# Layer-norm 1 statistics computed one sequence further ahead in the attention stage, with v-low work, the last loop trips and the first expert load rearranged to match

A Trainium2 kernel in raw Bass, reviewed for correctness before it was run.

## The reference

~~~python
import numpy as np
import jax
import jax.numpy as jnp
def _softmax(x, axis=-1):
    return jax.nn.softmax(x, axis=axis)
def _gelu(x):
    return jax.nn.gelu(x, approximate=True)
def _silu(x):
    return jax.nn.silu(x)
def _sigmoid(x):
    return jax.nn.sigmoid(x)
def _layernorm(x, axis=-1, eps=1e-05):
    m = jnp.mean(x, axis=axis, keepdims=True)
    v = jnp.var(x, axis=axis, keepdims=True)
    return (x - m) / jnp.sqrt(v + eps)
def _scatter_add(tgt, idx, src, axis=0):
    return tgt.at[idx].add(src)
def _segment_sum(src, seg, n):
    return jax.ops.segment_sum(src, seg, n)
kernel_name = 'mk_early_fusion_d1_tok_img768_r4_190a8d'
def setup_inputs(seed: int=0):
    np.random.seed(seed)
    _w = jnp.asarray
    def _rec_inputs():
        import jax
        import jax.numpy as jnp
        _rk = jax.random.key(seed)
        x = -0.00016672 + 0.999947 * jax.random.normal(jax.random.fold_in(_rk, 1), (32, 3, 96, 96), jnp.float32)
        txt = 0.00389224 + 1.14309 * jax.random.normal(jax.random.fold_in(_rk, 2), (32, 128, 192), jnp.float32)
        return (x, txt)
    x, txt = _rec_inputs()
    def _L0_tok_setup():
        import jax, jax.numpy as jnp
        import numpy as np
        P = 16
        def _patchify(x, p):
            B, C, H, W = x.shape
            gh, gw = (H // p, W // p)
            x = x.reshape(B, C, gh, p, gw, p)
            x = x.transpose(0, 2, 4, 1, 3, 5)
            return x.reshape(B, gh * gw, C * p * p)
        key = jax.random.key(seed)
        k1, k2, k3, k4, k5 = jax.random.split(key, 5)
        B, C, H, Wd = (64, 3, 96, 96)
        emb = 192
        L = H // P * (Wd // P)
        return {'x': jax.random.normal(k1, (B, C, H, Wd), dtype=jnp.float32), 'W': jax.random.normal(k2, (emb, C * P * P), dtype=jnp.float32) * 0.02, 'b': jax.random.normal(k3, (emb,), dtype=jnp.float32) * 0.02, 'cls_tok': jax.random.normal(k4, (1, 1, emb), dtype=jnp.float32), 'pos_emb': jax.random.normal(k5, (1, L + 1, emb), dtype=jnp.float32)}
    _L0_tok_all = _L0_tok_setup()
    _L0_tok_in = {k: v for k, v in _L0_tok_all.items() if k in ('W', 'b', 'cls_tok', 'pos_emb')}
    del _L0_tok_all
    def _L0_attn_setup():
        import jax, jax.numpy as jnp
        import numpy as np
        HIDDEN = 192
        HEADS = 8
        key = jax.random.key(seed)
        ks = jax.random.split(key, 5)
        b, n = (2, 256)
        x = jax.random.normal(ks[0], (b, n, HIDDEN), dtype=jnp.float32)
        W_qkv = jax.random.normal(ks[1], (HIDDEN, 3 * HIDDEN * HEADS), dtype=jnp.float32) * 0.02
        b_qkv = jnp.zeros((3 * HIDDEN * HEADS,), dtype=jnp.float32)
        W_proj = jax.random.normal(ks[2], (HEADS * HIDDEN, HIDDEN), dtype=jnp.float32) * 0.02
        b_proj = jnp.zeros((HIDDEN,), dtype=jnp.float32)
        return {'x': x, 'W_qkv': W_qkv, 'b_qkv': b_qkv, 'W_proj': W_proj, 'b_proj': b_proj}
    _L0_attn_all = _L0_attn_setup()
    _L0_attn_in = {k: v for k, v in _L0_attn_all.items() if k in ('W_qkv', 'b_qkv', 'W_proj', 'b_proj')}
    del _L0_attn_all
    def _L0_ffn_setup():
        import jax, jax.numpy as jnp
        import numpy as np
        import math
        B, S, D = (4, 1024, 192)
        E = 8
        TOP_K = 2
        H = 512
        CAP_F = 1.25
        EPS = 1e-06
        ALPHA = 1.0
        key = jax.random.key(seed)
        k0, k1, k2, k3 = jax.random.split(key, 4)
        x = jax.random.normal(k0, (B, S, D), jnp.float32)
        gate_w = jax.random.normal(k1, (E, D), jnp.float32) * 0.02
        w13 = jax.random.normal(k2, (E, 2 * H, D), jnp.float32) * 0.02
        w2 = jax.random.normal(k3, (E, D, H), jnp.float32) * 0.02
        norm_w = jnp.ones((E, D), jnp.float32)
        return {'x': x, 'gate_w': gate_w, 'w13': w13, 'w2': w2, 'norm_w': norm_w}
    _L0_ffn_all = _L0_ffn_setup()
    _L0_ffn_in = {k: v for k, v in _L0_ffn_all.items() if k in ('gate_w', 'w13', 'w2', 'norm_w')}
    del _L0_ffn_all
    return {'x': x, 'txt': txt, 'L0_tok_W': _L0_tok_in['W'], 'L0_tok_b': _L0_tok_in['b'], 'L0_tok_cls_tok': _L0_tok_in['cls_tok'], 'L0_tok_pos_emb': _L0_tok_in['pos_emb'], 'L0_attn_W_qkv': _L0_attn_in['W_qkv'], 'L0_attn_b_qkv': _L0_attn_in['b_qkv'], 'L0_attn_W_proj': _L0_attn_in['W_proj'], 'L0_attn_b_proj': _L0_attn_in['b_proj'], 'L0_ffn_gate_w': _L0_ffn_in['gate_w'], 'L0_ffn_w13': _L0_ffn_in['w13'], 'L0_ffn_w2': _L0_ffn_in['w2'], 'L0_ffn_norm_w': _L0_ffn_in['norm_w']}
def reference(x, txt, L0_tok_W, L0_tok_b, L0_tok_cls_tok, L0_tok_pos_emb, L0_attn_W_qkv, L0_attn_b_qkv, L0_attn_W_proj, L0_attn_b_proj, L0_ffn_gate_w, L0_ffn_w13, L0_ffn_w2, L0_ffn_norm_w):
    import jax
    import jax.numpy as jnp
    def _L0_tok_ref(x, W, b, cls_tok, pos_emb):
        import jax, jax.numpy as jnp
        import numpy as np
        P = 16
        def _patchify(x, p):
            B, C, H, W = x.shape
            gh, gw = (H // p, W // p)
            x = x.reshape(B, C, gh, p, gw, p)
            x = x.transpose(0, 2, 4, 1, 3, 5)
            return x.reshape(B, gh * gw, C * p * p)
        B = x.shape[0]
        patches = _patchify(x, P)
        emb = jnp.einsum('blk,ek->ble', patches, W) + b
        cls = jnp.broadcast_to(cls_tok, (B, 1, cls_tok.shape[-1]))
        emb = jnp.concatenate([cls, emb], axis=1)
        return emb + pos_emb
    def _L0_attn_ref(x, W_qkv, b_qkv, W_proj, b_proj):
        import jax, jax.numpy as jnp
        import numpy as np
        HIDDEN = 192
        HEADS = 8
        b, n, c = x.shape
        qkv = x @ W_qkv + b_qkv
        q, k, v = jnp.split(qkv, 3, axis=-1)
        q = q.reshape(b, HEADS, n, HIDDEN)
        k = k.reshape(b, HEADS, n, HIDDEN)
        v = v.reshape(b, HEADS, n, HIDDEN)
        energy = jnp.einsum('bhqd,bhkd->bhqk', q, k)
        scaling = jnp.float32(HIDDEN ** 0.5)
        attn = jax.nn.softmax(energy, axis=-1) / scaling
        out = jnp.einsum('bhal,bhlv->bhav', attn, v)
        out = out.reshape(b, n, HEADS * HIDDEN)
        return out @ W_proj + b_proj
    def _L0_ffn_ref(x, gate_w, w13, w2, norm_w):
        import jax, jax.numpy as jnp
        import numpy as np
        import math
        B, S, D = (4, 1024, 192)
        E = 8
        TOP_K = 2
        H = 512
        CAP_F = 1.25
        EPS = 1e-06
        ALPHA = 1.0
        Bx, Sx, Dx = x.shape
        N = Bx * Sx
        cap = int(math.ceil(CAP_F * TOP_K * N / E))
        xf = x.reshape(N, Dx)
        logits = xf.astype(jnp.float32) @ gate_w.T
        probs = jax.nn.softmax(logits, axis=-1)
        top_p, top_i = jax.lax.top_k(probs, TOP_K)
        w = top_p / jnp.sum(top_p, axis=-1, keepdims=True)
        flat_e = top_i.reshape(-1)
        onehot = jax.nn.one_hot(flat_e, E, dtype=jnp.int32)
        pos = jnp.take_along_axis(jnp.cumsum(onehot, axis=0) - 1, flat_e[:, None], axis=1)[:, 0]
        keep = pos < cap
        didx = flat_e * cap + jnp.minimum(pos, cap - 1)
        safe = jnp.where(keep, didx, E * cap)
        x_rep = jnp.repeat(xf, TOP_K, axis=0)
        buf = jnp.zeros((E * cap + 1, Dx), x.dtype).at[safe].set(x_rep)
        buf = buf[:-1].reshape(E, cap, Dx)
        z = 2.0 * buf
        z = z * jax.lax.rsqrt(jnp.mean(z * z, axis=-1, keepdims=True) + EPS)
        z = z * norm_w[:, None, :]
        gu = jnp.einsum('ecd,ehd->ech', z, w13)
        g, u = jnp.split(gu, 2, axis=-1)
        y = buf + ALPHA * jnp.einsum('ech,edh->ecd', jax.nn.silu(g) * u, w2)
        y_tok = y.reshape(E * cap, Dx)[didx]
        cw = (w.reshape(-1) * keep.astype(w.dtype)).astype(x.dtype)
        out = (cw[:, None] * y_tok).reshape(N, TOP_K, Dx).sum(axis=1)
        return out.reshape(Bx, Sx, Dx)
    h = _L0_tok_ref(x, L0_tok_W, L0_tok_b, L0_tok_cls_tok, L0_tok_pos_emb)
    h = jnp.concatenate([h, txt], axis=1)
    h = h + _L0_attn_ref(_layernorm(h, axis=-1), L0_attn_W_qkv, L0_attn_b_qkv, L0_attn_W_proj, L0_attn_b_proj)
    h = h + _L0_ffn_ref(_layernorm(h, axis=-1), L0_ffn_gate_w, L0_ffn_w13, L0_ffn_w2, L0_ffn_norm_w)
    return h
_drawn_inputs = setup_inputs
def setup_inputs(seed=0):
    import zlib
    import numpy as np
    out = dict(_drawn_inputs(seed))
    spreads = {'L0_attn_b_qkv': (0.0, 0.8), 'L0_attn_b_proj': (0.0, 0.1), 'L0_ffn_norm_w': (1.0, 0.6)}
    factors = {'L0_tok_b': 6.849,
     'L0_attn_W_qkv': 8.0,
     'L0_attn_W_proj': 8.0,
     'L0_ffn_gate_w': 8.0,
     'L0_ffn_w13': 8.0,
     'L0_ffn_w2': 8.0}
    for name, (base, spread) in spreads.items():
        noise = np.random.default_rng([zlib.crc32(name.encode()), seed]).standard_normal(out[name].shape)
        drawn = base * np.exp(spread * noise) if base else spread * noise
        out[name] = jnp.asarray(drawn.astype(out[name].dtype))
    for name, factor in factors.items():
        out[name] = (out[name] * factor).astype(out[name].dtype)
    return out
~~~

## The kernel before

This version passed the check below.

Parts that the change does not touch are left out, as marked.

~~~python
from contextlib import ExitStack
import concourse.bass as bass
from concourse import mybir
F32 = mybir.dt.float32
F32R = mybir.dt.float32r
I32 = mybir.dt.int32
ALU = mybir.AluOpType
ACT = mybir.ActivationFunctionType
AXIS = mybir.AxisListType
HEADS = 8
PATCH = 16
HIDDEN = 512
TOP_K = 2
TICKS = 64
CHUNKS = 4
TILES = 4
COUNT_STEP = 8
XT_STEP = 8
V_CHUNKS = ((0,), (1,), (2, 3))
LN_EPS = 1e-5
RMS_EPS = 1e-6
class Count:
# ... lines 23 to 28 left out
class Uses:
    WHO = {"q": "ad", "k": "ad", "zt": "a", "xt": "ad", "log": "d", "cnt": "d", "pv": "ad", "y": "d", "v": "a"}
# ... lines 31 to 55 left out
def build(nc, x, txt, tok_w, tok_b, cls_tok, pos_emb, w_qkv, b_qkv, w_proj, b_proj, gate_w, w13, w2, norm_w, out):
    B, C, IMG, _ = x.shape
    TXT, D = txt.shape[1:]
    GRID = IMG // PATCH
    IMG_T = GRID * GRID + 1
    S = IMG_T + TXT
    N = B * S
    E = gate_w.shape[0]
    CAP = -(-5 * TOP_K * N // (4 * E))
# ... lines 65 to 67 left out
    HALF = HEADS // 2
    assert HALF * S <= HEADS * T0
    SP = S + 1
    ROWS = S * HEADS
    W = HEADS * D
    ROW = D + 1 + E + 1
    TM = -(-CAP // (CHUNKS * TILES))
    TM += TM % 2
    SLOTS = CHUNKS * TILES * TM
    CN = TILES * TM
    HT = HIDDEN // 128
    ADDED = 16 * TILES * CHUNKS // 2
    KP = C * PATCH * PATCH
    KT = KP // 128
    SEQS = min(B, 16)
    RT = B // SEQS
    IR = SEQS * GRID
    PY = PATCH * IMG
    LAST = B - 1
    GB = 5
    uses = Uses(GB)
    images_rows = nc.dram_tensor("images_rows", (B, IMG_T, D), F32, kind="Internal").ap()
    v_rows = nc.dram_tensor("v_rows", (ROWS, D), F32, kind="Internal").ap()
    slot_rows = nc.dram_tensor("slot_rows", (E * SLOTS + 4 * T0, ROW), F32, kind="Internal").ap()
    persistent = ExitStack()
    with persistent:
        def sb(name, shape, dt=F32, at=None):
            return (at or persistent).enter_context(nc.sbuf_tensor(name, shape, dt))
        def sem(name):
            return persistent.enter_context(nc.semaphore(name))
        bank = [persistent.enter_context(nc.psum_tensor(f"bank{n}", [128, 512], F32)) for n in range(8)]
# ... lines 99 to 297 left out
        def load_tokens(eng, dst, b, signal):
            eng.dma_start(dst[0:IMG_T, 0, :], images_rows[b]).then_inc(signal, 16)
            eng.dma_start(dst[IMG_T:T0, 0, :], txt[b, 0:T0 - IMG_T, :]).then_inc(signal, 16)
            eng.dma_start(dst[0:T1, 1, :], txt[b, T0 - IMG_T:TXT, :]).then_inc(signal, 16)
        def position(part, turn, name, e=None):
            seq = [n for n in uses.lists[part] if e is None or e in uses.who(n)]
            c = uses.count(e)
            begin = {"before": 0, "after": None}.get(part, c.start(turn))
            if part == "after":
                begin = c.start(LAST) + uses.size("last", e)
            return begin + (seq.index(name) + 1)
        def part_of(turn):
            if not isinstance(turn, int):
                return "mid"
            return "first" if turn == 0 else "last" if turn == LAST else "mid"
        def ring_bank(part, name):
            begin = {"before": 0, "first": uses.size("before")}.get(part)
# ... lines 315 to 319 left out
        def carried(eng, row, carrier):
            cell = 1
            def wait(signal, value):
                nonlocal cell
                eng.wait_ge(signal, value)
                if not isinstance(value, int):
                    at = TICKS * row + cell
                    carrier(tick[0:1, at:at + 1])
                    cell += 1
            return wait
        def step_counter(eng, signal, wait=None):
            class Steps:
                start, n = 0, 0
                def turn(self, start):
                    self.start, self.n = start, 0
                def __call__(self, ins, carry=False):
                    self.n += 1
                    ins.then_inc(signal, 1)
                    (wait if wait and carry else eng.wait_ge)(signal, self.start + self.n)
            return Steps()
        @block.sync
        def _(sp):
# ... lines 342 to 399 left out
            sp.dma_start(proj_bias[:], b_proj.rearrange("(a d) -> a d", a=1).to_broadcast([T0, D])).then_inc(const_loaded, 16)
            with nc.allow_non_contiguous_dma(reason="few small columns"):
                gate_cols = gate_w.rearrange("e d -> d e")
                sp.dma_start(gate_t[:, 0, :], gate_cols[0:128, :]).then_inc(const_loaded, 16)
# ... lines 404 to 415 left out
            def store_v(b, turn, part, t):
                for n in range(4 * t, 4 * t + 4):
                    sp.wait_ge(ring_act, position(part, turn, ("v", n), "a"))
                    m = T1 if t else T0
                    sp.dma_start(v_chunk(n), v_out[0:m, n % 4, :]).then_inc(v_stored[n % 4], 16)
            def load_v(b, t):
                for stored in v_stored:
                    sp.wait_ge(stored, b * 32 + 16 * (t + 1))
                heads = v_rows.rearrange("(h s) d -> s h d", h=HEADS)[:, HALF * t:HALF * t + HALF, :]
                dst = v_l[:, HALF * t:HALF * t + HALF].bitcast(F32)
                sp.dma_start(dst[:, :, 0, :], heads[0:T0]).then_inc(v_loaded[t], 16)
                sp.dma_start(dst[0:T1, :, 1, :], heads[T0:S]).then_inc(v_loaded[t], 16)
            def double_q(turn, part):
                sp.wait_ge(ring_dve, position(part, turn, ("q", 3), "d"))
                sp.dma_start(q_h[64:128, 1, 0:ROWS].bitcast(F32), q_h[0:64, 1, 0:ROWS].bitcast(F32)).then_inc(q_doubled, 16)
            def next_h(i):
                sp.wait_ge(x_ready, 2 * i)
                load_tokens(sp, h_in, i, h_loaded)
            def turn(i, part, two_follow=True):
                if part != "first":
                    sp.wait_ge(h_mid_ready, i)
                load_v(i, 1)
                load_tokens(sp, h_res, i, res_loaded)
                if part != "last":
                    for loaded in v_loaded:
                        sp.wait_ge(loaded, i * 32 + 32)
                    store_v(i + 1, i, part, 0)
                    sp.wait_ge(ring_full, position(part, i, ("pv", HALF - 1)))
                    load_v(i + 1, 0)
                    if two_follow:
                        next_h(i + 2)
                sp.wait_ge(h_mid_ready, i + 1)
                sp.dma_start(out[bass.ds(i * S, T0), :], h_mid[:, 0, :]).then_inc(h_mid_stored, 16)
                sp.dma_start(out[bass.ds(i * S + T0, T1), :], h_mid[0:T1, 1, :]).then_inc(h_mid_stored, 16)
                if part != "last":
                    double_q(i, part)
                    store_v(i + 1, i, part, 1)
            sp.wait_ge(stage1_done, 4)
            sp.wait_ge(pads_ready, 2)
            load_tokens(sp, h_in, 0, h_loaded)
            store_v(0, 0, "before", 0)
            load_v(0, 0)
            store_v(0, 0, "before", 1)
            double_q(0, "before")
            next_h(1)
            def load_expert(e):
                rows = w13[e].rearrange("(t p) d -> p t d", p=128)
                sp.dma_start(up_raw[:, :, 0:D], rows).then_inc(ew_loaded, 16)
                sp.dma_start(up_raw[:, :, D:], rows[:, :, 128:D]).then_inc(ew_loaded, 16)
                sp.dma_start(down_raw[:, 0, :], w2[e, 0:128, :]).then_inc(ew_loaded, 16)
                sp.dma_start(down_raw[0:D1, 1, :], w2[e, 128:D, :]).then_inc(ew_loaded, 16)
            def load_z(e, chunks):
                for c in chunks:
                    src = slot_rows[bass.ds(e * SLOTS + c * CN, CN), :].rearrange("(t p) d -> p t d", p=TM)
                    sp.dma_start(zs_in[:, c, :, :], src).then_inc(z_loaded[c], 16)
            turn(0, "first")
            with sp.Fori(1, LAST - 1) as i:
                turn(i, "mid")
            turn(LAST - 1, "mid", two_follow=False)
            sp.wait_ge(ring_full, position("mid", LAST - 1, ("v", 7)))
            load_expert(0)
            turn(LAST, "last")
            sp.wait_ge(rows_scattered, 64 * B)
            sp.wait_ge(h_mid_stored, 32 * B)
            sp.wait_ge(stage2_done, 4)
            load_z(0, range(CHUNKS))
            def turn3(e):
                sp.wait_ge(ew_full, e * 6 + 6)
                load_expert(e + 1)
                for c in range(CHUNKS):
                    sp.wait_ge(y_ready, e * CHUNKS + (c + 1))
                    sp.wait_ge(tokens_read, e * CHUNKS + (c + 1))
                    load_z(e + 1, [c])
            turn3(0)
            with sp.Fori(1, E - 1) as e:
                turn3(e)
            for added in y_added:
                sp.wait_ge(added, ADDED * E)
        @block.gpsimd
        def _(pool):
            wait = carried(pool, 0, lambda to: nc.gpsimd.tensor_tensor(to, tick[0:1, 0:1], tick[0:1, 0:1], ALU.add))
            step = step_counter(pool, pool_step, wait)
            nc.gpsimd.memset(ident[:], 0.0).then_inc(const_made, 1)
            nc.gpsimd.memset(earlier[:], 1.0).then_inc(const_made, 1)
            nc.gpsimd.memset(real[:], 1.0).then_inc(const_made, 1)
            nc.gpsimd.memset(tick[:], 0.0).then_inc(const_made, 1)
            nc.gpsimd.memset(empty_row[:], 0.0).then_inc(const_made, 1)
            pool.wait_ge(const_made, 5)
            nc.gpsimd.affine_select(out=ident[:], in_=ident[:], compare_op=ALU.not_equal, fill=1.0, base=0,
                                    pattern=[[-1, 128]], channel_multiplier=1).then_inc(const_ready, 1)
# ... lines 506 to 511 left out
            nc.gpsimd.iota(expert_no[:], pattern=[[0, 2], [1, E]], base=-E, channel_multiplier=0,
                           allow_small_or_imprecise_dtypes=True).then_inc(const_ready, 1)
            nc.gpsimd.iota(slot_base[:], pattern=[[0, 2], [SLOTS, E]], base=0, channel_multiplier=0,
                           allow_small_or_imprecise_dtypes=True).then_inc(const_ready, 1)
            nc.gpsimd.iota(dump_row[:], pattern=[[2 * T0, 2], [T0, TOP_K]], base=E * SLOTS, channel_multiplier=1,
                           allow_small_or_imprecise_dtypes=True).then_inc(const_ready, 1)
            nc.gpsimd.iota(tile_first[:], pattern=[[TILES * TM, CHUNKS], [TM, TILES]], base=0, channel_multiplier=0,
                           allow_small_or_imprecise_dtypes=True).then_inc(const_ready, 1)
            nc.gpsimd.iota(empty_row[:, D:D + 1], pattern=[[0, 1]], base=N, channel_multiplier=1,
                           allow_small_or_imprecise_dtypes=True).then_inc(const_ready, 1)
            pool.wait_ge(const_ready, 10)
            nc.gpsimd.tensor_copy(earlier_r[:], earlier[:]).then_inc(const_ready, 1)
            pool.wait_ge(emb_stored, 16 * (B + 1))
            pool.wait_ge(bias_placed, 32)
            pool.engine_nop().then_inc(stage1_done, 1)
            pool.wait_ge(stage1_done, 4)
            for e in range(E):
                dst = slot_rows[e * SLOTS:(e + 1) * SLOTS, :].rearrange("(t p) d -> p t d", p=TM)
                pool.dma_start(dst, empty_row[:].unsqueeze(1).to_broadcast([TM, CHUNKS * TILES, ROW])).then_inc(slots_cleared, 16)
            pool.dma_start(out[N:N + SLOTS, :].rearrange("(t p) d -> p t d", p=TM),
                           empty_row[:, 0:D].unsqueeze(1).to_broadcast([TM, CHUNKS * TILES, D])).then_inc(slots_cleared, 16)
            def rs_start(which):
                v, y, t, u = (rs[:, which, k, :] for k in range(4))
                step(nc.gpsimd.tensor_scalar(v, mean_var[:, which, :, 1], LN_EPS, None, ALU.add))
                step(nc.gpsimd.tensor_tensor(y, v, minus_half[0:T0, 0:2], ALU.pow))
            def rs_polish(which):
                v, y, t, u = (rs[:, which, k, :] for k in range(4))
                step(nc.gpsimd.tensor_tensor(t, y, y, ALU.mult))
                step(nc.gpsimd.tensor_tensor(t, t, v, ALU.mult), carry=True)
                step(nc.gpsimd.tensor_scalar(u, t, -0.5, 1.5, ALU.mult, ALU.add))
                return nc.gpsimd.tensor_tensor(y, y, u, ALU.mult)
            def v_low(b, g):
                pool.wait_ge(v_high, b * HALF + (g // 2 + 1))
                nc.gpsimd.tensor_tensor(v_l[:, g], v_l[:, g].bitcast(F32), v_h[:, g].bitcast(F32), ALU.subtract).then_inc(v_ready, 1)
            def ln1_start(b):
                wait(ln1_stats, b + 1)
                nc.gpsimd.tensor_scalar(neg_mean[:], mean_var[:, 0, :, 0], -1.0, 0.0, ALU.mult, ALU.add)
                rs_start(0)
            def ln1_apply(t):
                m, r = neg_mean[:, t:t + 1], rs[:, 0, 1, t:t + 1]
                nc.gpsimd.tensor_scalar(x_norm[:, t, 0:D], h_in[:, t, :], m, r, ALU.add, ALU.mult)
                nc.gpsimd.tensor_scalar(x_norm[:, t, D:], h_in[:, t, 128:D], m, r, ALU.add, ALU.mult).then_inc(x_ready, 1)
            def rms_scale(b):
# ... lines 555 to 558 left out
                step(nc.gpsimd.tensor_tensor(t, y, y, ALU.mult))
                step(nc.gpsimd.tensor_tensor(t, t, v, ALU.mult), carry=True)
                step(nc.gpsimd.tensor_scalar(u, t, -1.0, 3.0, ALU.mult, ALU.add))
                step(nc.gpsimd.tensor_tensor(z_row[:, :, ROW - 1], y, u, ALU.mult), carry=True)
            def rank(b, first):
                pool.wait_ge(counts_ready, b + 1)
                pos_, keep, val = rt[:, 8], rt[:, 9], rt[:, 10]
                step(nc.gpsimd.tensor_tensor(pos_, counts[:, 0:2, :], base[:].unsqueeze(1).to_broadcast([T0, 2, E]), ALU.add))
                step(nc.gpsimd.tensor_tensor(base[:], base[:], counts[:, 2, :], ALU.add), carry=True)
                step(nc.gpsimd.tensor_scalar(keep, pos_, float(CAP), None, ALU.is_lt))
                step(nc.gpsimd.tensor_tensor(val, pos_, slot_base[:], ALU.add))
# ... lines 570 to 574 left out
                    step(nc.gpsimd.tensor_tensor(a, a, dump, ALU.add))
                    last = nc.gpsimd.tensor_tensor(slot_of[:, :, k, :], a, rt[:, 4 + k], ALU.mult)
                    if k == 0:
                        step(last)
                last.then_inc(slots_ranked, 1)
            def scatter(b):
                wait(slots_ready, b + 1)
                for t in range(2):
                    m = T1 if t else T0
                    for k in range(TOP_K):
                        pool.indirect_dma_start(
                            out=slot_rows, out_offset=bass.IndirectOffsetOnAxis(ap=slot_i[0:m, t, k:k + 1], axis=0),
                            in_=z_row[0:m, t, :], in_offset=None).then_inc(rows_scattered, 16)
            def residual(b):
                pool.wait_ge(res_loaded, b * 48 + 48)
                nc.gpsimd.tensor_tensor(h_res[:], h_res[:], proj_bias[:].unsqueeze(1).to_broadcast([T0, 2, D]),
                                        ALU.add).then_inc(res_biased, 1)
            def normed(g, i):
                pool.wait_ge(inv_ready, i * HEADS + (g + 1))
                p = probs[:, g % 3, :, 0:S]
                nc.gpsimd.tensor_tensor(p, p, row_inv[:, g, :].unsqueeze(2).to_broadcast([T0, 2, S]), ALU.mult).then_inc(probs_ready, 1)
            def turn(i, part, start):
                step.turn(start)
                for g in range(HEADS):
                    normed(g, i)
                    if part != "last":
                        if g == 2:
                            ln1_start(i + 1)
                        if g == 3:
                            step(rs_polish(0))
                        if g in (5, 6):
                            ln1_apply(g - 5)
                    if g in (4, 6):
                        v_low(i, HALF + (g - HALF) // 2)
                for g in (6, 7):
                    v_low(i, g)
                if part != "first":
                    rank(i - 1, False)
                residual(i)
                if part != "first":
                    scatter(i - 1)
                wait(ln2_stats, i + 1)
                rs_start(1)
                rs_polish(1).then_inc(ln2_rs, 1)
                if part != "last":
                    for g in range(HALF):
                        v_low(i + 1, g)
                rms_scale(i)
                return step.n
            pads = [q_h[:, :, ROWS:], q_l[:, ROWS:], q_l1[:, ROWS:], k_h[:, ROWS:], k_l[:, ROWS:], k_hl[:, ROWS:],
                    xt_h[:], xt_l[:], xt_l1[0:64, :], h_in[:], h_res[:], base[:], z_row[:]]
            for p in pads:
                step(nc.gpsimd.memset(p.bitcast(F32) if p.dtype == F32R else p, 0.0))
            step(nc.gpsimd.memset(xt_l1[64:128, :].bitcast(F32), 1.0))
            nc.gpsimd.iota(z_row[:, :, D:D + 1], pattern=[[T0, 2], [0, 1]], base=-S, channel_multiplier=1,
                           allow_small_or_imprecise_dtypes=True).then_inc(pads_ready, 1)
            wait(pads_ready, 2)
            at = step.n
            step.turn(at)
            ln1_start(0)
            step(rs_polish(0))
            for t in range(2):
                ln1_apply(t)
            for g in range(HALF):
                v_low(0, g)
            at += step.n
            n0 = turn(0, "first", at)
            pool.wait_ge(slots_cleared, 16 * (E + 1))
            n_mid = n0 + 11
            with pool.Fori(1, LAST) as i:
                assert turn(i, "mid", (i - 1) * n_mid + (at + n0)) == n_mid, step.n - n0
            at = at + n0 + (LAST - 1) * n_mid
            at += turn(LAST, "last", at)
            step.turn(at)
            rank(LAST, False)
            scatter(LAST)
            at += step.n
            wait(rows_scattered, 64 * B)
            pool.engine_nop().then_inc(stage2_done, 1)
            wait(stage2_done, 4)
            def act_lows(e, c, h):
                pool.wait_ge(act_high, e * CHUNKS * HT + (c * HT + h + 1))
                nc.gpsimd.tensor_tensor(act_l[:, c % 2, h, :], act[:, c % 2, h, :], act_h[:, c % 2, h, :].bitcast(F32),
                                        ALU.subtract).then_inc(act_low, 1)
            def add_rows(e, c, first):
                if c == 0 and not first:
                    for added in y_added:
                        wait(added, e * ADDED)
                wait(tokens_read, e * CHUNKS + (c + 1))
                wait(y_ready, e * CHUNKS + (c + 1))
                for t in range(TILES):
                    pool.indirect_dma_start(
                        out=out, out_offset=bass.IndirectOffsetOnAxis(ap=token_i[:, c, t:t + 1], axis=0),
                        in_=y_out[:, c % 2, t, :], in_offset=None, compute_op=ALU.add).then_inc(y_added[c % 2], 16)
            def turn3(e, first):
# ... lines 670 to 674 left out
                add_rows(e, CHUNKS - 1, first)
            turn3(0, True)
            with pool.Fori(1, E) as e:
                turn3(e, False)
        @block.scalar
        def _(a):
# ... lines 681 to 719 left out
            def use(part, i, name):
                a.wait_ge(ring_full, position(part, i, name))
                return ring_bank(part, name)
            def qk_high(i, part, kind, n):
# ... lines 724 to 734 left out
            def v_evac(i, part, b, n):
                src = use(part, i, ("v", n))
                m = T1 if n // 4 else T0
                if not (part == "before" and n < 4):
                    a.wait_ge(v_stored[n % 4], b * 32 + 16 * (n // 4))
                nc.scalar.activation(v_out[0:m, n % 4, :], src[0:m, 0:2 * D], ACT.Copy, scale=float(D) ** -0.5).then_inc(ring_act, 1)
# ... lines 741 to 880 left out
        def _(v):
# ... lines 882 to 943 left out
            def use(part, i, name):
                e = uses.who(name)
                if "a" in e:
                    v.wait_ge(ring_act, position(part, i, name, "a"))
                else:
                    v.wait_ge(ring_full, position(part, i, name))
                return ring_bank(part, name)
            def qk_low(i, part, kind, n):
# ... lines 952 to 963 left out
            def stat(which, src, b, signal):
                alone[which].turn(b)
                for t in range(2):
                    ins = nc.vector.bn_stats(stats[:, which, t, :], src[:, t, :])
                    if t:
                        alone[which](ins, carry=True)
                for t in range(2):
                    last = nc.vector.bn_aggr(mean_var[:, which, t, :], stats[:, which, t, :])
                last.then_inc(signal, 1)
            def apply(dst, src, which, t):
                return nc.vector.tensor_scalar(dst, src, mean_var[:, which, t, 0:1], rs[:, which, 1, t:t + 1],
                                               ALU.subtract, ALU.mult)
            def ln1_stat(b):
                v.wait_ge(h_loaded, b * 48 + 48)
                stat(0, h_in, b, ln1_stats)
# ... lines 979 to 1018 left out
            def route_counts(part, i, b):
                src = use(part, i, ("cnt", 0))[0:T0, 0:3 * E].rearrange("p (t e) -> p t e", t=3)
                nc.vector.tensor_copy(counts[:], src).then_inc(ring_dve, 1)
                v.wait_ge(ring_dve, position(part, i, ("cnt", 0), "d"))
                nc.vector.memset(r1[:, 5], 0.0).then_inc(counts_ready, 1)
            def route_slots(b):
# ... lines 1025 to 1028 left out
            def maxes(i, g):
                v.wait_ge(scores_full, i * HEADS + (g + 1))
                src = score_bank[g % 2][0:T0, 0:2 * SP].rearrange("p (t s) -> p t s", t=2)
                nc.vector.tensor_reduce(neg_max[:, g, :].unsqueeze(2), src[:, :, 0:S], AXIS.X, ALU.max, negate=True).then_inc(max_ready, 1)
            def invs(i, g):
                v.wait_ge(exp_done, i * HEADS + (g + 1))
# ... lines 1035 to 1045 left out
            def y_evac(i, part):
                v.wait_ge(res_biased, i + 1)
                if part != "first":
                    v.wait_ge(h_mid_stored, i * 32)
                for t in range(2):
                    src = use(part, i, ("y", t))
                    m = T1 if t else T0
                    nc.vector.tensor_tensor(h_mid[0:m, t, :], src[0:m, 0:D], h_res[0:m, t, :], ALU.add).then_inc(ring_dve, 1)
                v.wait_ge(ring_dve, position(part, i, ("y", 1), "d"))
                nc.vector.memset(r1[:, 5], 0.0).then_inc(h_mid_ready, 1)
            def ln2_apply(i, part):
                v.wait_ge(ln2_rs, i + 1)
                if part != "first":
                    v.wait_ge(rows_scattered, i * 64)
                for t in range(2):
                    last = apply(z_row[:, t, 0:D], h_mid[:, t, :], 1, t)
                last.then_inc(z_ready, 1)
                v.wait_ge(z_ready, i + 1)
                for t in range(2):
                    z = z_row[:, t, 0:D]
                    ins = nc.vector.tensor_tensor_reduce(square[:], z, z, 1.0, 0.0, ALU.mult, ALU.add, rms[:, 0, t:t + 1])
                    if t == 0:
                        step(ins)
                ins.then_inc(z_squares, 1)
            def turn(i, part, start):
                step.turn(start)
                nxt = part != "last"
                for s in range(2, HEADS + 3):
                    if s < HEADS:
                        maxes(i, s)
                    if 3 <= s <= HEADS:
                        invs(i, s - 1)
                    if 4 <= s <= HEADS:
                        o_low(i, part, s - 4)
                    if s - 2 < HEADS:
                        probs_t_l(i, s - 2)
                    if s == 2 and nxt:
                        ln1_stat(i + 1)
                    if part != "first":
                        if s == 3:
                            choose_expert(1)
                        if s == 5:
                            choose_weights()
                        if s == COUNT_STEP:
                            route_counts(part, i, i - 1)
                    if s == XT_STEP and nxt:
                        xt_low(i, part)
                    if s >= HEADS:
                        o_low(i, part, s - 3)
                if part != "first":
                    route_slots(i - 1)
                y_evac(i, part)
                stat(1, h_mid, i, ln2_stats)
                if nxt:
                    for n in range(2):
                        qk_low(i, part, "q", n)
                ln2_apply(i, part)
                if nxt:
                    for n in range(2, 4):
                        qk_low(i, part, "q", n)
                    for n in range(4):
                        qk_low(i, part, "k", n)
                route_logits(part, i, i)
                choose_likelihood(i)
                if nxt:
                    maxes(i + 1, 0)
                    maxes(i + 1, 1)
                    invs(i + 1, 0)
                choose_expert(0)
                if nxt:
                    invs(i + 1, 1)
                return step.n
            step(nc.vector.memset(probs[:], 0.0))
            nc.vector.memset(v_l[:].bitcast(F32), 0.0).then_inc(pads_ready, 1)
            v.wait_ge(pads_ready, 2)
            nc.vector.memset(logits[:], 0.0)
            step(nc.vector.memset(h_mid[:], 0.0))
            at = step.n
            step.turn(at)
            ln1_stat(0)
            at += step.n
            xt_low(0, "before")
            for kind in "qk":
                for n in range(4):
                    qk_low(0, "before", kind, n)
            for g in range(2):
                maxes(0, g)
            for g in range(2):
                invs(0, g)
            n0 = turn(0, "first", at)
            n_mid = n0 + 9
            with v.Fori(1, LAST) as i:
                got = turn(i, "mid", (i - 1) * n_mid + (at + n0))
                assert got == n_mid, got - n0
            at = at + n0 + (LAST - 1) * n_mid
            at += turn(LAST, "last", at)
            step.turn(at)
            choose_expert(1)
            choose_weights()
            route_counts("after", 0, LAST)
            route_slots(LAST)
            at += step.n
            def up_low(e, u):
                v.wait_ge(ew_high, e * 6 + (u + 1))
                src = bank[u][:].rearrange("p (r k d) -> p r k d", r=2, k=2)
                w = up_w[:, 2 * u:2 * u + 2]
                nc.vector.tensor_tensor(up_l[:, 2 * u:2 * u + 2, :], src[:, :, 0], w[:, :, 0].bitcast(F32), ALU.subtract)
                nc.vector.tensor_tensor(w[64:128, :, 1], src[64:128, :, 1], w[64:128, :, 1].bitcast(F32), ALU.subtract).then_inc(ew_low, 1)
            def down_low(e, u):
                v.wait_ge(ew_high, e * 6 + (u + 5))
                hs = slice(2 * u, 2 * u + 2)
                nc.vector.tensor_tensor(down_l[:, hs, :], bank[4 + u][:, 0:2 * D].rearrange("p (h d) -> p h d", h=2),
                                        down_h[:, hs, :].bitcast(F32), ALU.subtract).then_inc(ew_low, 1)
            for u in range(4):
                up_low(0, u)
            for u in range(2):
                down_low(0, u)
# ... lines 1163 to 1165 left out
            def z_scale(e, c):
                v.wait_ge(z_loaded[c], e * 16 + 16)
                if not (isinstance(e, int) and e == 0 and c < 2):
                    v.wait_ge(zt_full, e * CHUNKS + (c - 1))
                for t in range(TILES):
# ... lines 1171 to 1173 left out
                last.then_inc(z_scaled, 1)
                if not (isinstance(e, int) and e == 0):
                    v.wait_ge(y_added[c % 2], e * ADDED - (64 if c < 2 else 0))
                number = zs_in[:, c, :, D]
# ... lines 1178 to 1192 left out
            def y_rows(e, c, first):
                v.wait_ge(z_weighted, e * CHUNKS + (c + 1))
                if not (first and c < 2):
                    v.wait_ge(y_added[c % 2], e * ADDED + 16 * TILES * (c // 2))
                for u in range(2):
# ... lines 1198 to 1232 left out
            zt_l(0, 0)
            turn3(0, True, True)
            with v.Fori(1, E - 1) as e:
                turn3(e, False, True)
            turn3(E - 1, False, False)
        @block.tensor
        def _(pe):
# ... lines 1240 to 1316 left out
            def qk(i, part, kind, n):
                dst = use(part, i, (kind, n))
                first = (0 if kind == "q" else W) + 2 * n * D
                for k in range(3):
                    cols = slice(first + 128 * k, first + 128 * k + 128)
                    last = passes(dst[:, k * SP:(k + 1) * SP], turned(products(x_side(), w_side(cols))))
                last.then_inc(ring_full, 1)
            def xt(i, part, b):
                dst = use(part, i, ("xt", 0))
                pe.wait_ge(x_ready, 2 * b + 2)
                for t in range(2):
                    m = T1 if t else T0
                    for k in range(2):
                        last = nc.tensor.transpose(dst[:, k * S + t * T0:k * S + t * T0 + m],
                                                   x_norm[0:m, t, 128 * k:128 * k + 128], ident[0:m, 0:m])
                last.then_inc(ring_full, 1)
            def v_product(i, part, n):
                dst = use(part, i, ("v", n))
                if n == 0:
                    pe.wait_ge(ring_dve, position(part, i, ("xt", 0), "d"))
                t, c = n // 4, n % 4
                m = T1 if t else T0
                cols = slice(2 * W + c * 2 * D, 2 * W + (c + 1) * 2 * D)
                passes(dst[0:m, 0:2 * D], products(x_side(t), w_side(cols))).then_inc(ring_full, 1)
            def zt(part, i, b):
                dst = use(part, i, ("zt", 0))
                pe.wait_ge(z_ready, b + 1)
                for t in range(2):
                    m = T1 if t else T0
                    nc.tensor.transpose(dst[:, t * T0:t * T0 + m], z_row[0:m, t, 0:128], ident[0:m, 0:m])
                    last = nc.tensor.transpose(dst[0:D1, S + t * T0:S + t * T0 + m], z_row[0:m, t, 128:D], ident[0:m, 0:m])
                last.then_inc(ring_full, 1)
            def gate(part, i, b):
                dst = use(part, i, ("log", 0))
                pe.wait_ge(ring_act, position(part, i, ("zt", 0), "a"))
                for t in range(2):
                    m = T1 if t else T0
                    cols = slice(t * T0, t * T0 + m)
                    last = passes(dst[0:m, t * E:(t + 1) * E], [(z_t[:, 0, cols], gate_t[:, 0, :]), (z_t[0:D1, 1, cols], gate_t[0:D1, 1, :])])
                last.then_inc(ring_full, 1)
            def counting(part, i, b):
                dst = use(part, i, ("cnt", 0))
# ... lines 1359 to 1361 left out
                passes(dst[0:T0, E:2 * E], [(ones_r[:], m0), (earlier_r[:], m1)])
                passes(dst[0:T0, 2 * E:3 * E], [(ones_r[:], m0), (ones_r[:], m1)]).then_inc(ring_full, 1)
            def scores(i, g):
                if g < 2:
# ... lines 1366 to 1386 left out
            def pv(i, part, g):
# ... lines 1388 to 1390 left out
                for d0, d1, col in ((0, 128, 0), (128, D, SP)):
# ... lines 1392 to 1396 left out
                    last = passes(dst[0:d1 - d0, col:col + SP], pairs)
                last.then_inc(ring_full, 1)
            def project(i, part):
                pe.wait_ge(ring_dve, position(part, i, ("pv", HEADS - 1), "d"))
                for t in range(2):
                    dst = use(part, i, ("y", t))
                    m = T1 if t else T0
                    pairs = []
                    for j in range(HEADS):
# ... lines 1406 to 1408 left out
                        pairs += [(oh, wp_h[:, j, :]), (oh, wp_l[:, j, :]), (ol, wp_h[:, j, :]),
                                  (ohh, wp_hl[:, j, :]), (ol1, wp_hl[0:64, j, :])]
                    passes(dst[0:m, 0:D], pairs).then_inc(ring_full, 1)
            def turn(i, part):
                nxt = part != "last"
# ... lines 1414 to 1436 left out
                if nxt:
                    v_product(i, part, 5)
                    pe.wait_ge(q_doubled, i * 16 + 32)
                    pe.wait_ge(ring_dve, position(part, i, ("k", 3), "d"))
                    for g in range(2):
                        scores(i + 1, g)
# ... lines 1443 to 1449 left out
            pe.wait_ge(q_doubled, 16)
            pe.wait_ge(ring_dve, position("before", 0, ("k", 3), "d"))
            for g in range(2):
                scores(0, g)
# ... lines 1454 to 1464 left out
            def down_turn(e, u):
# ... lines 1466 to 1469 left out
                last.then_inc(ew_full, 1)
            pe.wait_ge(ring_dve, position("after", LAST, ("cnt", 0), "d"))
            pe.wait_ge(ring_act, uses.count("a").start(LAST) + uses.size("last", "a"))
            pe.wait_ge(ew_loaded, 64)
            for u in range(4):
# ... lines 1475 to 1547 left out
_INS = ["x", "txt", "L0_tok_W", "L0_tok_b", "L0_tok_cls_tok", "L0_tok_pos_emb", "L0_attn_W_qkv", "L0_attn_b_qkv",
# ... lines 1549 to 1553 left out
def kernel(**inputs):
# ... lines 1555 to 1559 left out
    for name in _INS:
        a = np.ascontiguousarray(inputs[name])
        arrays[f"in_{name}"] = a
        args.append(nc.dram_tensor(f"in_{name}", a.shape, mybir.dt.from_np(a.dtype), kind="ExternalInput").ap())
# ... lines 1564 to 1567 left out
    out = nc.dram_tensor("out_rows", (rows, width), F32, kind="ExternalOutput").ap()
# ... lines 1569 to 1572 left out
~~~

## The change

The mean, variance and reciprocal square root of the first layer norm are prepared in the turn before they are needed. VectorE computes the statistics of sequence i+2 late in turn i, GpSimd finishes them at the end of that turn, and turn i+1 only applies them after heads 2 and 3. The freed GpSimd slots take the v-low subtractions one per head. Turn LAST-1 is unrolled on both engines because nothing follows by two, and the first expert's weights load after the last V load.

~~~diff
--- before.py
+++ after.py
@@ -434,8 +434,11 @@
             def turn(i, part, two_follow=True):
                 if part != "first":
                     sp.wait_ge(h_mid_ready, i)
                 load_v(i, 1)
+                if part == "last":
+                    sp.wait_ge(ring_full, position("mid", LAST - 1, ("v", 7)))
+                    load_expert(0)
                 load_tokens(sp, h_res, i, res_loaded)
                 if part != "last":
                     for loaded in v_loaded:
                         sp.wait_ge(loaded, i * 32 + 32)
@@ -471,11 +474,9 @@
             turn(0, "first")
             with sp.Fori(1, LAST - 1) as i:
                 turn(i, "mid")
             turn(LAST - 1, "mid", two_follow=False)
-            sp.wait_ge(ring_full, position("mid", LAST - 1, ("v", 7)))
-            load_expert(0)
-            turn(LAST, "last")
+            turn(LAST, "last", two_follow=False)
             sp.wait_ge(rows_scattered, 64 * B)
             sp.wait_ge(h_mid_stored, 32 * B)
             sp.wait_ge(stage2_done, 4)
             load_z(0, range(CHUNKS))
@@ -592,23 +593,16 @@
             def normed(g, i):
                 pool.wait_ge(inv_ready, i * HEADS + (g + 1))
                 p = probs[:, g % 3, :, 0:S]
                 nc.gpsimd.tensor_tensor(p, p, row_inv[:, g, :].unsqueeze(2).to_broadcast([T0, 2, S]), ALU.mult).then_inc(probs_ready, 1)
-            def turn(i, part, start):
+            def turn(i, part, start, two_follow=True):
                 step.turn(start)
                 for g in range(HEADS):
                     normed(g, i)
-                    if part != "last":
-                        if g == 2:
-                            ln1_start(i + 1)
-                        if g == 3:
-                            step(rs_polish(0))
-                        if g in (5, 6):
-                            ln1_apply(g - 5)
-                    if g in (4, 6):
-                        v_low(i, HALF + (g - HALF) // 2)
-                for g in (6, 7):
-                    v_low(i, g)
+                    if g in (2, 3) and part != "last":
+                        ln1_apply(g - 2)
+                    if g in (4, 5, 6, 7):
+                        v_low(i, g)
                 if part != "first":
                     rank(i - 1, False)
                 residual(i)
                 if part != "first":
@@ -619,8 +613,11 @@
                 if part != "last":
                     for g in range(HALF):
                         v_low(i + 1, g)
                 rms_scale(i)
+                if two_follow:
+                    ln1_start(i + 2)
+                    step(rs_polish(0))
                 return step.n
             pads = [q_h[:, :, ROWS:], q_l[:, ROWS:], q_l1[:, ROWS:], k_h[:, ROWS:], k_l[:, ROWS:], k_hl[:, ROWS:],
                     xt_h[:], xt_l[:], xt_l1[0:64, :], h_in[:], h_res[:], base[:], z_row[:]]
             for p in pads:
@@ -636,16 +633,19 @@
             for t in range(2):
                 ln1_apply(t)
             for g in range(HALF):
                 v_low(0, g)
+            ln1_start(1)
+            step(rs_polish(0))
             at += step.n
             n0 = turn(0, "first", at)
             pool.wait_ge(slots_cleared, 16 * (E + 1))
             n_mid = n0 + 11
-            with pool.Fori(1, LAST) as i:
+            with pool.Fori(1, LAST - 1) as i:
                 assert turn(i, "mid", (i - 1) * n_mid + (at + n0)) == n_mid, step.n - n0
-            at = at + n0 + (LAST - 1) * n_mid
-            at += turn(LAST, "last", at)
+            at = at + n0 + (LAST - 2) * n_mid
+            at += turn(LAST - 1, "mid", at, two_follow=False)
+            at += turn(LAST, "last", at, two_follow=False)
             step.turn(at)
             rank(LAST, False)
             scatter(LAST)
             at += step.n
@@ -1066,9 +1066,9 @@
                     ins = nc.vector.tensor_tensor_reduce(square[:], z, z, 1.0, 0.0, ALU.mult, ALU.add, rms[:, 0, t:t + 1])
                     if t == 0:
                         step(ins)
                 ins.then_inc(z_squares, 1)
-            def turn(i, part, start):
+            def turn(i, part, start, two_follow=True):
                 step.turn(start)
                 nxt = part != "last"
                 for s in range(2, HEADS + 3):
                     if s < HEADS:
@@ -1078,10 +1078,8 @@
                     if 4 <= s <= HEADS:
                         o_low(i, part, s - 4)
                     if s - 2 < HEADS:
                         probs_t_l(i, s - 2)
-                    if s == 2 and nxt:
-                        ln1_stat(i + 1)
                     if part != "first":
                         if s == 3:
                             choose_expert(1)
                         if s == 5:
@@ -1102,8 +1100,10 @@
                 ln2_apply(i, part)
                 if nxt:
                     for n in range(2, 4):
                         qk_low(i, part, "q", n)
+                    if two_follow:
+                        ln1_stat(i + 2)
                     for n in range(4):
                         qk_low(i, part, "k", n)
                 route_logits(part, i, i)
                 choose_likelihood(i)
@@ -1127,19 +1127,20 @@
             xt_low(0, "before")
             for kind in "qk":
                 for n in range(4):
                     qk_low(0, "before", kind, n)
+            ln1_stat(1)
             for g in range(2):
                 maxes(0, g)
             for g in range(2):
                 invs(0, g)
             n0 = turn(0, "first", at)
             n_mid = n0 + 9
-            with v.Fori(1, LAST) as i:
-                got = turn(i, "mid", (i - 1) * n_mid + (at + n0))
-                assert got == n_mid, got - n0
-            at = at + n0 + (LAST - 1) * n_mid
-            at += turn(LAST, "last", at)
+            with v.Fori(1, LAST - 1) as i:
+                assert turn(i, "mid", (i - 1) * n_mid + (at + n0)) == n_mid, step.n - n0
+            at = at + n0 + (LAST - 2) * n_mid
+            at += turn(LAST - 1, "mid", at, two_follow=False)
+            at += turn(LAST, "last", at, two_follow=False)
             step.turn(at)
             choose_expert(1)
             choose_weights()
             route_counts("after", 0, LAST)
~~~

## The check

The check is the build for the chip, then a run in the instruction-level simulator with its race detector on. The run must end, and the outputs must be finite and agree with the reference within bounds. The ways it can end:

A. it passes
B. a data race: two accesses to the same memory (SBUF, PSUM or DRAM) that nothing orders, a PSUM bank conflict among them
C. a semaphore race: a wait that different increments can meet, or an increment or clear that is not ordered with a wait and can change what the wait sees
D. deadlock or hang: instructions wait on each other for ever, whether the build finds the cycle, the simulator stops, or the run times out
E. NaN or inf turns up in an output or on the way
F. wrong values: finite, but they differ from the reference by more than the check allows
G. a read of memory that was never written or still holds another tile's data, or an access out of bounds
H. the build refuses the kernel: no space, an operand or instruction that the hardware rules do not allow, or a check of the builder such as low-precision accumulation
I. the chip stops the program with an error

## The review, before the run

**Coverage of sequences.** `ln1_stat(0)` and `ln1_stat(1)` run before the turns. Turns 0..LAST-2 run `ln1_stat(i + 2)`, which gives 2..LAST. GpSimd matches with `ln1_start(0)`, `ln1_start(1)`, then `ln1_start(i + 2)`. `ln1_apply` in turn i serves i+1, so `x_ready` reaches 2(i+2) in turn i, the value `next_h(i + 2)` waits for.

**h_in.** The load of i+2 follows `sp.wait_ge(x_ready, 2 * i)`. That wait follows both readers of the old rows: `ln1_apply(i+1)`, and before it `ln1_stat(i+1)` through `ln1_stats`. `h_loaded` at 48 per sequence never has two loads in flight.

**mean_var, stats, neg_mean, rs[0].** VectorE overwrites `mean_var[:, 0]` for i+2 only after `h_loaded`. That chain runs back through sync and `x_ready` to GpSimd having consumed i+1. `ln1_start(i+2)` overwrites `neg_mean` and `rs` after the same chain. This also covers the prologue, where only `v_low` lies between `ln1_apply(0)` and `ln1_start(1)`. `step(rs_polish(0))` waits before any later `ln1_apply`.

**x_norm.** It is now written after `normed(2, i)` instead of after `normed(5, i)`. `inv_ready` ≥ 8i+3 implies exp and scores of sequence i. TensorE issues those after `xt` of sequence i, its last reader. Safe.

**Step counts.**
- The layer-norm 1 part is still 2+3+1 = 6 steps per ordinary GpSimd turn, and `rank` still makes mid differ from first by 11.
- The loop now covers 1..LAST-2, and the base `at + n0 + (LAST - 2) * n_mid` agrees.
- Turn LAST-1 returns six fewer steps and `at +=` uses the real number.
- On VectorE the statistics use `alone[0]`, so the difference of 9 holds.
- `tick` cells are consumed once per traced loop, in the same number.

**Deadlock in the prologue.** VectorE waits for h(1) before `maxes(0, g)`. Sync reaches `next_h(1)` after the v 4..7 stores and `double_q`. These need q low, already done, and ScalarE's v evacuations. TensorE waits `q_doubled` before `scores(0, g)`, so those evacuations already had to precede any exp. No cycle.

**Deadlock in a turn.** VectorE now stops between q 3 and k 0 for h(i+2). Sync issues that load before `sp.wait_ge(h_mid_ready, i + 1)`. It needs v 0..3 evacuated, `pv` 3 full and `x_ready`. The first needs `xt_low` at step 8, earlier in VectorE's order. It holds if v 0..3 precede the k products in the ring. `V_CHUNKS` beside `XT_STEP` suggests steps 8 to 10, but the list is not shown.

**Least trusted place.** `v_low(i, 6)` now stands before `normed(7, i)` and needs `v_high` ≥ 4i+4. If ScalarE made that last pair only after work on head 7's probabilities, the two would wait on each other. `load_v(i, 1)` fills heads 4..7 together at the start of the turn. So the pair is likely ready before `normed(7, i)`. Order and count of `v_ready` are unchanged.

**Loop end.** The GpSimd body now ends in a plain register wait instead of a carried one. Elsewhere the carry seems to protect a following `tensor_scalar` or DMA. The next compute here is `normed(0)`, a `tensor_tensor`. The old code already followed `step(rs_polish(0))` with the plain wait of `normed(4)`.

**load_expert(0).** It keeps its `("v", 7)` wait and is issued strictly later on the same queue. `load_v(LAST, 1)` already needs that product stored, so nothing new blocks. The function is defined before `turn` is called.

**Unrolled turn LAST-1.** `position("mid", LAST - 1, ...)` with an integer was already used on sync. TensorE and ScalarE semaphore values are absolute, so their loops may stay longer.

**Numerics.** The same arithmetic runs on the same data.

Chances: A 85, B 3, C 2, D 6, E 0.5, F 1, G 0.5, H 2, I 0.

Forecast: A

## The result

The version passed the check.

## Which parts matter

Each of these was run through the same check:

- the change without its part at lines 438 to 477 (from `load_tokens(sp, h_res, i, res_loaded)`) of the kernel before: passed the check
- the change without its part at lines 623 to 640 (from `return step.n`) of the kernel before: gave wrong values ("output 0 (32, 165, 192): relative error 8.045e-01 (under 2e-2 is asked for); farthest at (20, 65, 139): 57.09772491455078 for -103.29122924804688")

## Why

The change moves one producer chain a turn earlier, so it needs every buffer of that chain to be free by then, every count to end in the right place, and no new circle of waits. The check passed. The orders below are read from the code.

**h_in, mean_var, neg_mean, rs.** All four are single buffers, and one handshake protects them. `next_h(i + 2)` runs `sp.wait_ge(x_ready, 2 * i)` with i+2 in place of i, so it waits for 2i+4. `ln1_apply` adds one per call and two per sequence, so 2i+4 means that sequences 0..i+1 have been applied. VectorE's `v.wait_ge(h_loaded, b * 48 + 48)` follows that load, and `wait(ln1_stats, b + 1)` follows VectorE. `ln1_start(i + 2)` therefore cannot overwrite `neg_mean` or `rs[:, 0]` before `ln1_apply` of i+1 has read them.

**x_norm.** It is now written after `normed(2, i)` and `normed(3, i)`. `pool.wait_ge(inv_ready, i * HEADS + (g + 1))` implies scores of sequence i, which come after `xt` of sequence i, the last reader.

**The range.** B is 32, so LAST is 31. The two starts before the turns cover sequences 0 and 1, and turns 0..29 cover 2..31. The loop makes trips 1..29, which is LAST - 2, and `at = at + n0 + (LAST - 2) * n_mid` agrees.

GpSimd's `if two_follow:` does not stand under a test of `part`, so turns 30 and 31 both need the flag off. Left on in turn 30, GpSimd would wait for `ln1_stats` of 33 and nothing would ever load sequence 32. That would be a hang (not run).

**Step counts.** Each start and polish is 2 + 3 + 1 = 6 steps. Before turn 0 the new pair stands ahead of `at += step.n`. Placed after it, turn 0's waits would be six too low and would pass early (not run). The assertion on `n_mid` compares ordinary turns only. Turn 30 is six steps shorter and is counted by its own return value.

**What the partial runs decide.** Without the part at lines 623 to 640, which on the printed diff is the two GpSimd insertions, the output was wrong by 8.045e-01 relative. Only `ln1_start(0)` remains there, so sequences 1..31 would be normalised with sequence 0's mean and scale. The worst element, in sequence 20, fits this. That run was reported as wrong values, not as a hang or a race. No wait shown depends on those lines having run, since `x_ready` comes from `ln1_apply` alone and the bases of the `pool_step` waits are recounted when the lines are absent.

Without the part at lines 438 to 477 the kernel still passed. The place of `load_expert(0)` is therefore not needed for a right result. Sync's new `two_follow=False` in the last turn does nothing, because it is read only under `part != "last"`.

**Not settled.** No run tries the GpSimd lines in another position; one run leaves them out. The order of v 0..3 against the k products, and ScalarE's order for the last `v_high` pair, lie in lines left out. The pass shows that they do not deadlock here. It does not show how much slack they leave, nor whether the change is faster.

## On a chip

No chip run is shown. The Trainium skill's GPSIMD Engine Reference warns that consecutive Pool instructions do not order the eight cores against each other; by the code, the layer-norm 1 operations that were moved read and write matching partitions, and the steps of `rs_start` and `rs_polish` wait through `step`; the write of `neg_mean` has no increment of its own, before the change as after it. Whether the shorter distance between `ln1_apply` and head 2 brings time or stalls on a chip rests on nothing shown.

## The review in hindsight

The forecast was right. The step that decided it was under **mean_var, stats, neg_mean, rs[0]**: "That chain runs back through sync and `x_ready` to GpSimd having consumed i+1." It closes the main danger of working a turn ahead with single buffers, and it was carried over to the prologue as well.

The count of six steps per start and polish, with turn LAST-1 using "the real number", closed the second danger. The review also judged correctly that nothing new blocks in the `load_expert(0)` move; the run without that part passed too.

The place it trusted least, `v_low(i, 6)` before `normed(7, i)`, and the order of v 0..3 against k depend on lines left out. It said that the list for the latter was not shown, and put a 6 in 100 chance on deadlock.

One small gap remains. It gave the range 0..LAST-2 but did not separate the flags. On GpSimd `two_follow=False` is essential in the last turn, because no test of `part` guards it. In the last turn it changes nothing on VectorE or on sync. The printed code shows this.

## What to carry to other kernels

When a producer is moved a turn ahead without a second buffer, follow the semaphore chain from the new write back to the last read of the old value, and do it for the prologue too. Then count the ends: which items the prologue covers, which last trips must skip the work, and whether step bases use the shorter trip's real count. Check separately that each consumer's values were refreshed: with the producing lines removed, this kernel was reported only for wrong values, because the signal that lets others go on comes from the consumer of those values.
